# A change to a kernel

A Trainium2 kernel in raw Bass for eight cores. Each change is traced through the code before it is run; then its result is given, and at the end why.

## The inputs

From the reference program:

~~~python
kernel_name = 'mk_vit_tower_cls_d4_tok_img1024_r4_60f518'
~~~

The reference program's inputs, by name, type and shape, before any split over the cores:

~~~text
x: float32 [4, 5, 128, 128]
cls_tok: float32 [1, 1, 256]
L0_tok_W: float32 [320, 256]
L0_tok_gamma: float32 [256]
L0_attn_WQ: float32 [1024, 256]
L0_attn_bQ: float32 [1024]
L0_attn_WK: float32 [1024, 256]
L0_attn_bK: float32 [1024]
L0_attn_WV: float32 [1024, 256]
L0_attn_bV: float32 [1024]
L0_attn_WO: float32 [256, 1024]
L0_attn_bO: float32 [256]
L0_attn_Wg: float32 [1024, 256]
L0_attn_bg: float32 [1024]
L0_attn_alpha_logit: float32 [16, 64]
L0_attn_ln_gamma: float32 [256]
L0_attn_ln_beta: float32 [256]
L0_ffn_w1_shared: float32 [256, 1024]
L0_ffn_w2_shared: float32 [1024, 256]
L0_ffn_w1_routed: float32 [8, 256, 1024]
L0_ffn_w2_routed: float32 [8, 1024, 256]
L0_ffn_w_router: float32 [256, 8]
L1_attn_W_qkv: float32 [3072, 256]
L1_attn_b_qkv: float32 [3072]
L1_attn_W_o: float32 [256, 1024]
L1_attn_b_o: float32 [256]
L1_ffn_Wg: float32 [16, 256]
L1_ffn_W1: float32 [16, 256, 256]
L1_ffn_b1: float32 [16, 256]
L1_ffn_W2: float32 [16, 256, 256]
L1_ffn_b2: float32 [16, 256]
L1_ffn_W3: float32 [16, 256, 256]
L1_ffn_b3: float32 [16, 256]
L2_attn_Wq: float32 [256, 256]
L2_attn_Wk: float32 [256, 256]
L2_attn_Wv: float32 [256, 256]
L2_ffn_classifier_weight: float32 [40, 256]
L2_ffn_e_score_correction_bias: float32 [40]
L2_ffn_gate_up_proj: float32 [40, 256, 256]
L2_ffn_down_proj: float32 [32, 256, 128]
L3_attn_W_in: float32 [256, 1024]
L3_attn_W_delta: float32 [512, 512]
L3_attn_b_delta: float32 [512]
L3_attn_W_B: float32 [512, 16]
L3_attn_W_C: float32 [512, 16]
L3_attn_A_log: float32 [512, 16]
L3_attn_D_param: float32 [512]
L3_attn_W_out: float32 [512, 256]
L3_ffn_gate_w: float32 [8, 256]
L3_ffn_gate_b: float32 [8]
L3_ffn_w1: float32 [8, 1024, 256]
L3_ffn_b1: float32 [8, 1024]
L3_ffn_w2: float32 [8, 256, 1024]
L3_ffn_b2: float32 [8, 256]
~~~

## The kernel

This version passes the check below. Parts that the changes do not touch are left out, as marked.

~~~python
from contextlib import ExitStack
import numpy as np
import concourse.bass as bass
from concourse import mybir
P = 128
D = 256
C = D // P
CORES = 8
B = 4
N = 257
T = N + 1
OWN = 130
PRE = N - OWN
PF = 320
EPS = 1e-5
# ... lines 16 to 18 left out
SCW = SC0 + SC1
EMIN, EMAX = -8, 128
NEXP = EMAX - EMIN + 1
# ... lines 22 to 24 left out
HP = 8
A0_W = 4 * C * P + D + 4 + P
A1_W = 3 * C * P + D + 3 + P
A2_W = QUADS * 2 * C * P
DI, NS, KT = 512, 16, 4
class Ffn:
    def __init__(self, name, units, mt, gated, experts, rows, top, width, ahead, lag, up_load, dn_load):
# ... lines 32 to 37 left out
        self.up_w, self.dn_w = mats * C * mt * P, mt * D
# ... lines 39 to 46 left out
FFNS = [Ffn("f0", 9, 8, False, 8, 9, 2, T, 1, 0, 1, 1), Ffn("f1", 16, 2, True, 16, 16, 4, T, 3, 6, 2, 4),
        Ffn("f2", 32, 1, True, 40, 33, 6, T, 5, 11, 4, 8), Ffn("f3", 8, 8, False, 8, 8, 1, OWN, 1, 0, 1, 1)]
def columns(*parts):
    at, table = 0, {}
    for n, w in parts:
# ... lines 52 to 62 stand in the diff
LOADS += [("a3_in", 0, 2048), ("a3_delta", 0, 2048), ("a3_bcout", 0, 128 + 1024)] + FFNS[3].loads()
PLACE = {(what, which): k for k, (what, which, _) in enumerate(LOADS)}
WR_AT, WR_W = {}, 0
for _f in FFNS:
    WR_AT[_f.name] = WR_W
# ... lines 68 to 70 left out
def build(nc, dram, out):
# ... lines 72 to 78 left out
    with ctx:
        def sb(name, shape, dtype=f32):
            return ctx.enter_context(nc.sbuf_tensor(name, shape, dtype))
        sems = {}
        def sem(name):
            if name not in sems:
                assert len(sems) < 157, sorted(sems)
                sems[name] = ctx.enter_context(nc.semaphore(name))
            return sems[name]
        HT = sb("HT", [P, C, T])
        HO = sb("HO", [P, C, OWN])
        XN = sb("XN", [P, C, T])
        XN2 = sb("XN2", [P, C, T])
        XC = sb("XC", [P, C, T])
        SQ = sb("SQ", [P, C, T])
# ... lines 94 to 99 stand in the diff
        route_vals, route_repl = (sb(f"route_{x}", [P, TILES, EXPERTS + 8]) for x in ("vals", "repl"))
        route_top8, route_red = sb("route_top8", [P, TILES, 8]), sb("route_red", [P, 4, TILES])
        route_grp, route_grpr = (sb(f"route_{x}", [P, TILES, 10]) for x in ("grp", "grpr"))
        cwt = sb("cwt", [P, T])
        ring = sb("ring", [P, RING, RING_W])
        region = (nc.sbuf_base + 31) // 32 * 32
        class Arena:
            def __init__(self, at):
                self.at = at
            def take(self, name, *shape, dtype=f32, rows=P):
                t = nc.alloc_sbuf_tensor_at(name, [P] + list(shape), dtype, offset=region + 4 * self.at)
                self.at += (int(np.prod(shape)) + 7) // 8 * 8
                assert region + 4 * self.at <= nc.sbuf_usable_end, (name, self.at)
                return t[tuple([slice(0, rows)] + [slice(None)] * len(shape))]
        ps = ctx.enter_context(nc.psum_tensor("ps", [P, 8, BANK], f32))
        def const(name):
            a, b = CONSTS[name]
            return consts[:, a:b]
# ... lines 118 to 124 stand in the diff
            return row.unsqueeze(1).broadcast_to([row.shape[0], n, row.shape[1]])
        def raw(what, which=0):
            k = PLACE[what, which]
            return ring[:, k % RING, 0:LOADS[k][2]]
        def loaded(eng, what, which=0):
            k = PLACE[what, which]
# ... lines 131 to 137 stand in the diff
            count = high_count = 0
            def __init__(self, src, dst, ready, w=T, scale=1.0, eps=0, gamma=None, hi=None):
                self.src, self.dst, self.ready, self.parts = src, dst, ready, list(enumerate(parts(w)))
                self.scale, self.eps, self.gamma, self.hi = scale, eps, gamma, hi
                self.n, self.first_high = Norm.count + 1, Norm.high_count + 1
                Norm.count += len(self.parts)
                Norm.high_count += len(self.parts) * (hi is not None)
            def done(self, i=-1):
                return sem("ln_out"), self.n + i % len(self.parts)
            def high(self):
                return sem("ln_hi"), self.first_high + len(self.parts) - 1
            def pe(self, pe):
                pe.wait_ge(*self.ready)
                for i, c in self.parts:
                    for k in range(C):
                        mm = pe.matmul(ps[:, i, 0:c.stop - c.start], mean_mat, self.src[:, k, c], start=(k == 0), stop=(k == C - 1))
                    mm.then_inc(sem("ln_mean"), 1)
                keep_clock(pe, 2)
                for i, c in self.parts:
                    pe.wait_ge(sem("ln_sq"), self.n + i)
                    for k in range(C):
# ... lines 159 to 168 stand in the diff
                    act.activation(SQ[:, 0, c], ps[:, 2 + i, 0:c.stop - c.start], ACT.Ln, bias=epsc[:, self.eps:self.eps + 1], scale=self.scale).then_inc(sem("ln_log"), 1)
                for i, c in self.parts:
                    act.wait_ge(sem("ln_log"), self.n + i)
                    act.activation(SQ[:, 1, c], SQ[:, 0, c], ACT.Exp, scale=-0.5).then_inc(sem("ln_rstd"), 1)
            def scaled(self, dve, to, i, c):
                dve.wait_ge(sem("ln_rstd"), self.n + i)
                rstd = SQ[:, 1, c]
                if self.gamma is None:
                    return dve.tensor_tensor(to[:, :, c], XC[:, :, c], over(rstd, C), ALU.mult)
                for k in range(C):
                    ins = dve.scalar_tensor_tensor(to[:, k, c], XC[:, k, c], self.gamma[:, k:k + 1], rstd, ALU.mult, ALU.mult)
                return ins
            def dve(self, dve):
                for i, c in self.parts:
                    dve.wait_ge(sem("ln_mean"), self.n + i)
                    dve.tensor_tensor(XC[:, :, c], self.src[:, :, c], over(ps[:, i, 0:c.stop - c.start], C), ALU.subtract).then_inc(sem("ln_cent"), 1)
                if self.hi is not None:
                    for i, c in self.parts:
                        self.scaled(dve, self.hi, i, c).then_inc(sem("ln_hi"), 1)
                for i, c in self.parts:
                    self.scaled(dve, self.dst, i, c).then_inc(sem("ln_out"), 1)
        def ready_table(act, func):
            act.activation(epsc[:, 4:5], epsc[:, 0:1], func)
# ... lines 192 to 208 left out
                    mm = pe.matmul(out, w[0], x[1], start=False, stop=(k == len(pairs) - 1))
            return mm
        ar = Arena(floor)
        xt = ar.take("xt", 3, D)
        wtok = ar.take("wtok", 3, D)
# ... lines 214 to 225 stand in the diff
                for k in range(3):
# ... lines 227 to 233 stand in the diff
            dve.memset(epsc[:, 0:1], EPS).then_inc(sem("ln_eps"), 1)
# ... lines 235 to 244 stand in the diff
            dve.wait_ge(*tok_norm.done())
            cls_column(dve).then_inc(sem("h0"), 1)
        n0 = Norm(HT, XN, (sem("h0"), 1), scale=1.0 + EPS, eps=1, gamma=vec("ln_gamma"))
        ar = Arena(floor)
# ... lines 249 to 251 left out
        powt, powr = ar.take("powt", HP, NEXP), ar.take("powr", HP, NEXP)
        lga = ar.take("lga", 4, HP)
# ... lines 254 to 258 left out
        at0 = [ar.take(f"at0{i}", SCW) for i in range(2)]
        vt0 = [ar.take(f"vt0{i}", 2, P) for i in range(2)]
        og0 = ar.take("og0", N)
        rs0 = ar.take("rs0", 2, T)
        lastp, lastv, vl0 = ar.take("lastp", 2), ar.take("lastv", 1), ar.take("vl0", 2)
        E0 = -EMIN
        def R(e):
# ... lines 266 to 271 stand in the diff
                s = n % 2
                pe.wait_ge(sem("pair_wl"), n + 1)
                if n:
                    pe.wait_ge(sem("a0_vg"), n)
# ... lines 276 to 278 left out
                def feature_major(bank, i):
                    for k in range(C):
                        mm = split3(pe, ps[:, bank, 0:T], [x[:, (i * C + k) * P:(i * C + k + 1) * P] for x in w],
# ... lines 282 to 324 left out
            def mix(n):
                pe.wait_ge(sem("pair_vsb"), n + 1)
                if n == HP - 1:
                    keep_clock(pe, 10)
                pe.wait_ge(sem("pair_added"), n + 1)
                pe.matmul(ps[:, 3, 0:1], const("headones"), lastp[:, n % 2:n % 2 + 1], start=True, stop=True).then_inc(sem("a0_last"), 1)
                for h in range(2):
# ... lines 332 to 334 left out
                    mm = pe.matmul(o[:, P:N], v[:, 1, :], at0[h][:, SC0:SCW], start=False, stop=True)
                mm.then_inc(sem("pair_o"), 1)
            def output(n):
                if n == HP - 1:
                    keep_clock(pe, 4)
# ... lines 340 to 344 left out
            keep_clock(pe, 5, bank=6)
            scores(0)
            project(1)
            for n in range(HP):
                mix(n)
                if n + 1 < HP:
                    scores(n + 1)
                output(n)
# ... lines 353 to 380 stand in the diff
            def split(n):
                loaded(act, "a0", n)
                if n >= 2:
                    act.wait_ge(sem("a0_proj"), 2 * n - 2)
# ... lines 385 to 392 stand in the diff
                act.wait_ge(*n0.done(i))
                for k in range(C):
                    ins = act.activation(xs[0][:, k, c], XN[:, k, c], ACT.Identity, bias=vec("ln_beta")[:, k:k + 1])
                ins.then_inc(sem("pair_xh"), 1)
# ... lines 397 to 403 stand in the diff
                act.activation(q0[n % 2], ps[:, 0, 0:N], ACT.Identity, bias=w[:, 1280:1281]).then_inc(sem("a0_q"), 1)
                act.activation(k0[n % 2], ps[:, 1, 0:N], ACT.Identity, bias=w[:, 1281:1282]).then_inc(sem("pair_qk"), 1)
                act.wait_ge(sem("a0_proj"), 2 * n + 2)
                act.activation(g0[n % 2], ps[:, 2, 0:N], ACT.Silu, bias=w[:, 1283:1284]).then_inc(sem("a0_vg"), 1)
# ... lines 408 to 411 left out
            ready_table(act, ACT.Ln)
        def a0_dve(dve):
# ... lines 414 to 417 left out
            n0.dve(dve)
            for i, c in n0.parts:
                dve.wait_ge(*n0.done(i))
                for k in range(C):
                    ins = dve.tensor_scalar(XN2[:, k, c], XN[:, k, c], vec("ln_beta")[:, k:k + 1], None, ALU.add)
                ins.then_inc(sem("a0_xn"), 1)
            for i, c in n0.parts:
                dve.wait_ge(sem("a0_xn"), i + 1)
                dve.wait_ge(sem("pair_xh"), i + 1)
# ... lines 427 to 440 stand in the diff
                bq, bk = (raw("a0", n)[:, 1280 + x:1281 + x] for x in range(2))
                def view(bank, w):
                    return ps[:, bank, 0:2 * P].rearrange("p (a b) -> p a b", b=w)
                def powered(to, x, bias, power):
                    return dve.scalar_tensor_tensor(to, x, bias, power, ALU.add, ALU.mult)
                dve.wait_ge(sem("a0_pow"), n + 1)
                dve.wait_ge(sem("a0_q"), n + 1)
                powered(q16, view(0, 16), bq, over(up[:, E0 - 8:E0 + 8], 16))
                powered(q32, view(0, 64)[:, :, 32:64], bq, over(up[:, E0:E0 + 32], 4))
                dve.wait_ge(sem("pair_qk"), n + 1)
                powered(kB, view(1, 32), bk, over(down[:, R(24):R(24) + 32], 8))
                powered(kA, view(1, 32)[:, :, 0:16], bk, over(down[:, R(8):R(8) + 16], 8))
                dve.tensor_tensor(lastp[:, n % 2:n % 2 + 1], q[:, N - 1:N], k[:, N - 1:N], ALU.mult)
                powered(k32, view(1, 64)[:, :, 0:32], bk, over(down[:, R(32):R(32) + 32], 4)).then_inc(sem("a0_prep"), 1)
            def tokens(n):
# ... lines 456 to 458 left out
                dve.tensor_tensor(vt0[n % 2], ps[:, 7, 0:2 * P].rearrange("p (a b) -> p a b", b=P), over(w[:, 1284:1284 + P], 2), ALU.add)\
                    .then_inc(sem("pair_vsb"), 1)
            def mask(n):
                dve.wait_ge(sem("pair_s"), 2 * n + 2)
                for h in range(2):
                    dve.copy_predicated(at0[h], const("causal").bitcast(u32), ps[:, 4 + h, 0:SCW]).then_inc(sem("a0_at"), 1)
# ... lines 465 to 473 left out
            def add(n):
                dve.wait_ge(sem("pair_y"), n + 1)
                for d in range(C):
                    ins = dve.tensor_tensor(HT[:, d, 0:N], HT[:, d, 0:N], ps[:, 3 + 3 * d, 0:N], ALU.add)
# ... lines 478 to 483 stand in the diff
            for n in range(HP):
                gate(n)
                if n + 2 < HP:
                    split(n + 2)
# ... lines 488 to 495 left out
        def a0_pool(pool):
            for h in range(2):
                pool.memset(at0[h], 0.0).then_inc(sem("a0_zero"), 1)
            for n in range(HP):
                up, down = powt[:, n, :], powr[:, n, :]
                pool.wait_ge(sem("a0_pow"), n + 1)
                pool.wait_ge(sem("a0_q"), n + 1)
                q, k = q0[n % 2], k0[n % 2]
                pool.tensor_tensor(q64, q[:, 0:2 * P].rearrange("p (a b) -> p a b", b=P)[:, :, 64:P], over(up[:, E0:E0 + 64], 2), ALU.mult)
                pool.tensor_tensor(q128, q[:, P:N], up[:, E0:E0 + P + 1], ALU.mult)
                pool.wait_ge(sem("pair_qk"), n + 1)
                pool.tensor_tensor(k64, k[:, 0:2 * P].rearrange("p (a b) -> p a b", b=P)[:, :, 0:64], over(down[:, R(64):R(64) + 64], 2), ALU.mult)
                pool.tensor_tensor(k128, k[:, 0:2 * P].rearrange("p (a b) -> p a b", b=P), over(down[:, R(P):R(P) + P], 2), ALU.mult)\
                    .then_inc(sem("a0_prepg"), 1)
        h_a0 = (sem("pair_added"), HP + 1)
        class Layer:
            steps = preset = 0
            all = []
            def __init__(self, f, src, ready):
# ... lines 515 to 517 left out
                self.norm = Norm(src, XN, ready, w=f.width, hi=xs[0] if f.split else None)
# ... lines 519 to 529 left out
            def sem(self, n):
                return sem(f"ff_{n}")
            def total(self, n):
                f, p = self.f, self.p
                every, plain, split = f.units * f.groups, not f.gated, f.split
                return {"xs": len(parts(f.width)) * split, "wuhi": every * split, "wu": every * split, "wdhi": f.units * f.dn_parts * split, "wd": f.units * f.dn_parts * split,
# ... lines 536 to 542 left out
            def wait(self, eng, n, v):
                if v > 0:
                    eng.wait_ge(*self.at(n, v))
# ... lines 546 to 552 left out
            def logits_pe(self, pe):
# ... lines 554 to 556 left out
                for j, t0 in enumerate(self.tiles):
                    for k in range(C):
                        mm = pe.matmul(ps[:, f.route_bank, j * 40:j * 40 + f.experts], XN[:, k, t0:t0 + P], self.wr[:, k, :], start=(k == 0), stop=(k == C - 1))
                mm.then_inc(self.sem("logits"), 1)
            def turn(self, pe):
                self.wait(pe, "cw", 1)
                for j, t0 in enumerate(self.tiles):
                    mm = pe.transpose(ps[0:self.f.rows, self.f.route_bank + 1, t0:t0 + P], self.cw[:, j, 0:self.f.rows], ident)
# ... lines 565 to 572 left out
            def weight_row(self, eng, u):
                for i, (a, b, tile) in enumerate(self.chunks):
                    if a <= u < b:
                        self.wait(eng, f"rows{i}", 16)
                        return tile[:, u - a, :]
            def hidden(self, pe, u, g):
# ... lines 579 to 585 left out
                for i in range(2):
                    a, m = (i, g) if f.gated else (0, 2 * g + i)
                    for k in range(C):
                        col = ((a * C + k) * f.mt + m) * P
                        if not f.split:
                            mm = pe.matmul(self.bank(u * f.groups + g, i), raw("f3_up", u)[:, col:col + P], XN[:, k, 0:w], start=(k == 0), stop=(k == C - 1))
                            continue
                        mm = split3(pe, self.bank(u * f.groups + g, i), [x[:, col:col + P] for x in self.wu[u % self.slots]],
                                    [x[:, k, 0:w] for x in xs], k == 0, k == C - 1)
                return mm
            def first_hidden(self, pe):
                f, w = self.f, self.f.width
                jobs = []
                for i in range(2):
                    a, m = (i, 0) if f.gated else (0, i)
                    cols = [((a * C + k) * f.mt + m) * P for k in range(C)]
                    jobs.append((self.bank(0, i), [([x[:, c:c + P] for x in self.wu[0]], [x[:, k, 0:w] for x in xs]) for k, c in enumerate(cols)]))
                def low_ready():
                    self.logits_pe(pe)
                    self.wait(pe, "xs", len(parts(w)))
# ... lines 606 to 635 left out
            def tokens_dve(self, dve):
# ... lines 637 to 641 left out
                for i, c in enumerate(parts(w)):
                    dve.wait_ge(*self.norm.done(i))
                    dve.tensor_tensor(xs[1][:, :, c], XN[:, :, c], xs[0][:, :, c].bitcast(f32), ALU.subtract).then_inc(self.sem("xs"), 1)
# ... lines 645 to 678 left out
            def route_act(self, act):
                e = self.f.experts
                if self.p in ("f0", "f2"):
                    self.wait(act, "shifted", 1)
                    act.activation(self.prob[:, :, 0:e], self.lg[:, :, 0:e], ACT.Exp).then_inc(self.sem("prob"), 1)
                if self.p == "f1":
                    self.wait(act, "logits", 1)
                    act.activation(self.lg[:, :, 0:e], self.logits(), ACT.Exp, scale=-1.0).then_inc(self.sem("prob"), 1)
            def route_dve(self, dve):
# ... lines 688 to 690 left out
                scale = spread(red[:, 2, :], e)
# ... lines 692 to 699 left out
                if self.p == "f0":
                    yield from self.normaliser(dve, pr)
                    yield from st(dve, dve.tensor_tensor(value, pr, scale, ALU.mult))
# ... lines 703 to 705 left out
                    last = dve.tensor_tensor(x[:, :, 1:e + 1], x[:, :, 1:e + 1], scale, ALU.mult)
                if self.p == "f1":
# ... lines 708 to 718 left out
                    last = dve.scalar_tensor_tensor(x[:, :, 0:e], x[:, :, 0:e], 2.5, scale, ALU.mult, ALU.mult)
                if self.p == "f2":
                    yield from self.normaliser(dve, pr)
                    yield from st(dve, dve.tensor_tensor(pr, pr, scale, ALU.mult))
                    yield from st(dve, dve.tensor_tensor(value, pr, over(vec("score_b"), nt), ALU.add))
# ... lines 724 to 728 left out
                if self.p == "f3":
                    yield from st(dve, dve.tensor_tensor(value, logits, over(vec("gate_b"), nt), ALU.add))
                    yield from self.top(dve, 1, e, v, r)
                    last = dve.tensor_tensor(x[:, :, 0:e], chosen, value, ALU.not_equal)
# ... lines 733 to 737 left out
        class Gated(Layer):
# ... lines 739 to 752 left out
            def bank(self, G, i):
# ... lines 754 to 765 left out
            def pe(self, pe):
# ... lines 767 to 769 left out
                for s in self.steps_range():
                    o = s - f.lag - 3
                    for g in range(f.groups):
                        G = s * f.groups + g
# ... lines 774 to 781 left out
                keep_clock(pe, 4, bank=0)
            def output(self, pe, o):
# ... lines 784 to 788 left out
                if self.p == "f1" and o == 0:
                    for d in range(C):
                        pe.matmul(ps[:, 4 + d, 0:w], vec("f1_b2")[0:16, d * P:(d + 1) * P], self.cwt, start=True, stop=False)
                fresh, final = o == 0 and self.p != "f1", o == f.units - 1
                for d in range(C):
                    for m in range(f.mt):
                        mm = split3(pe, ps[:, 4 + d, 0:w], [x[:, m * D + d * P:m * D + (d + 1) * P] for x in self.wd[o % 4]],
                                    [x[:, m, :] for x in self.hid[o % 3]], fresh and m == 0, final and m == f.mt - 1)
                mm.then_inc(self.sem("out"), 1)
            def act(self, act):
                f, w = self.f, self.f.width
                self.norm.act(act)
                self.route_act(act)
                for s in self.steps_range():
                    v, l = s - f.lag, s - f.lag - 1
                    if s == f.units:
                        ready_table(act, ACT.Ln)
                    for g in range(f.groups):
                        if g == 0 and 0 <= l < f.units:
                            self.wait(act, "raws", l + 1)
                            self.wait(act, "out", l - 2)
                            act.copy(self.hid[l % 3][0], self.prod[l % len(self.prod)]).then_inc(self.sem("hi"), 1)
                        if s < f.units:
                            G = s * f.groups + g
                            self.wait(act, "hps", G + 1)
                            self.wait(act, "raw", G - 1)
                            bias = vec("f1_b1")[:, s * f.mt + g:s * f.mt + g + 1] if self.p == "f1" else 0.0
                            act.activation(self.sig[G % 2], self.bank(G, 0), ACT.Silu, bias=bias).then_inc(self.sem("sig"), 1)
                        if s + f.ahead < f.units:
                            self.high_up(act, s + f.ahead, g)
                        if (s, g) == self.out_at:
                            self.rows_out(act)
                        if (s, g) == self.in_at:
                            self.rows_in(act)
                        if g:
                            continue
                        if 0 <= v < f.units:
                            self.high_dn(act, v, 0)
            def dve(self, dve):
# ... lines 828 to 833 left out
                for s in self.steps_range():
                    v, l = s - f.lag, s - f.lag - 2
                    for g in range(f.groups):
# ... lines 837 to 843 left out
                        if s < f.units:
                            G = s * f.groups + g
                            self.wait(dve, "sig", G + 1)
                            self.wait(dve, "hid", s - len(self.prod) + 1)
                            x, q = self.bank(G, 1), self.prod[s % len(self.prod)][:, g, :]
                            if self.p == "f1":
                                ins = dve.scalar_tensor_tensor(q, x, vec("f1_b3")[:, s * f.mt + g:s * f.mt + g + 1], self.sig[G % 2], ALU.add, ALU.mult)
# ... lines 851 to 868 left out
                dve.tensor_tensor(HT[:, :, :], HT[:, :, :], ps[:, 4:6, 0:w], ALU.add).then_inc(self.sem("added"), 1)
            def pool(self, pool):
                f = self.f
                for v in range(f.units):
# ... lines 873 to 875 left out
                    pool.tensor_tensor(q, q, over(cwb, f.groups), ALU.mult).then_inc(self.sem("raws"), 1)
                    if self.p == "f2" and v == 24:
                        pool.tensor_tensor(XC[:, :, :], XN[:, :, :], over(self.weight_row(pool, f.units), C), ALU.mult).then_inc(self.sem("zero"), 1)
                        self.wait(pool, "zero", 1)
                        pool.tensor_tensor(HT[:, :, :], HT[:, :, :], XC[:, :, :], ALU.add).then_inc(self.sem("zero"), 1)
        class Plain(Layer):
            def place(self, ar):
# ... lines 883 to 891 left out
                if p == "f0":
                    self.chunks = [(0, 2, SQ[:, :, :]), (2, 4, XC[:, :, :]), (4, f.rows, ar.take(f"{p}rows", f.rows - 4, w))]
                else:
                    self.chunks = [(0, f.rows, ar.take(f"{p}rows", f.rows, w))]
            def bank(self, G, i):
# ... lines 897 to 907 left out
            def pe(self, pe):
# ... lines 909 to 911 left out
                def unit_hidden(u):
                    for g in range(f.groups):
                        G = u * f.groups + g
# ... lines 915 to 918 left out
                def outputs(u):
                    bank = self.out_bank(u)
# ... lines 921 to 925 left out
                    for d in range(C):
                        if u == 0 and d == 1:
                            self.turn(pe)
                        for m in range(f.mt):
                            col, first, last = m * D + d * P, m == 0, m == f.mt - 1
                            out = ps[:, bank + d, 0:w]
                            if d == 0 and m % 2 == 0:
                                G = u * f.groups + m // 2 + 1
# ... lines 934 to 950 left out
            def act(self, act):
                f, w = self.f, self.f.width
                self.norm.act(act)
                if f.split:
                    self.route_act(act)
                for u in range(f.units):
                    for g in range(f.groups):
                        G = u * f.groups + g
                        self.wait(act, "hps", G + 1)
                        if f.split:
                            self.wait(act, "hid", G - 2)
                            act.activation(self.raw[G % 3], self.bank_pair(G), ACT.Silu).then_inc(self.sem("sig"), 1)
                        else:
                            self.wait(act, "out", u - 1)
                            for i in range(2):
                                m = 2 * g + i
                                ins = act.activation(self.hid[u % 2][0][:, m, :], self.bank(G, i), ACT.Relu,
                                                     bias=vec("f3_b1")[:, u * f.mt + m:u * f.mt + m + 1])
                            ins.then_inc(self.sem("sig"), 1)
                        if f.split and u + 1 < f.units:
                            self.high_up(act, u + 1, g)
                        if f.split:
                            self.high_dn(act, u, g)
                        if (u, g) == (1, f.groups - 1):
                            self.rows_out(act)
                        if (u, g) == (2, 0):
                            self.rows_in(act)
                if f.split:
                    ready_table(act, ACT.Ln)
                    self.wait(act, "out", f.units - 1)
            def dve(self, dve):
# ... lines 982 to 987 left out
                def scale(u):
# ... lines 989 to 994 left out
                            ins = dve.scalar_tensor_tensor(o[:, d, :], x[:, d, :], vec("f3_b2")[:, u * C + d:u * C + d + 1], k, ALU.add, ALU.mult)
# ... lines 996 to 1002 left out
                for u in range(f.units):
# ... lines 1004 to 1007 left out
                    for g in range(f.groups):
                        G = u * f.groups + g
# ... lines 1010 to 1054 left out
        def a1_pe(pe):
# ... lines 1056 to 1085 left out
            def mix(n):
                pe.wait_ge(sem("pair_added"), HP + 1 + n + 1)
# ... lines 1088 to 1145 left out
        def a1_dve(dve):
# ... lines 1147 to 1157 left out
            dve.tensor_copy(hide_query, const("hide_query")).then_inc(sem("a1_hide"), 1)
            for c in range(C):
                h = HT[:, c, 0:N]
                dve.tensor_scalar(h, h, vec("bO1")[:, c:c + 1], None, ALU.add).then_inc(sem("a1_bias"), 1)
            dve.wait_ge(sem("a1_bias"), C)
            dve.sem_inc(sem("pair_added"), 1)
# ... lines 1164 to 1187 left out
            def add(n):
# ... lines 1189 to 1191 left out
                ins.then_inc(sem("pair_added"), 1)
# ... lines 1193 to 1209 left out
        h_a1 = (sem("pair_added"), HP + 1 + HP + 1)
# ... lines 1211 to 1229 left out
        def a2_pe(pe):
# ... lines 1231 to 1241 left out
            def project(j):
# ... lines 1243 to 1246 left out
                for i in range(2):
                    for k in range(C):
                        col = ((2 * j + i) * C + k) * P
# ... lines 1250 to 1328 left out
            for j in range(QUADS):
                for x in range(4):
# ... lines 1331 to 1334 left out
                    if x == 3 and j % 2:
                        if j == QUADS - 1:
                            keep_clock(pe, 4, bank=0)
                        final(j // 2)
            keep_clock(pe, 6, bank=0)
        def a2_act(act):
            n2.act(act)
            def projected(j):
                b = 4 + 2 * (j % 2)
                act.wait_ge(sem("a2_proj"), 2 * j + 1)
                act.activation(q2[j], ps[:, b, 0:N], ACT.Copy, scale=QS)
                act.wait_ge(sem("a2_proj"), 2 * j + 2)
                act.activation(k2[j], ps[:, b + 1, 0:N], ACT.Identity, bias=const("k_one")).then_inc(sem("a2_qk"), 1)
            def exps(u):
# ... lines 1349 to 1353 left out
                act.activation(pt2[j % 2][:, t, 2 * p:2 * p + 2, :], ps[:, b:b + 2, 0:N], ACT.Exp).then_inc(sem("a2_e"), 1)
# ... lines 1355 to 1366 left out
            act.activation(pl2, ps[0:HEADS, 7, 0:N], ACT.Exp).then_inc(sem("a2_el"), 1)
# ... lines 1368 to 1373 left out
        def a2_dve(dve):
            n2.dve(dve)
            def taken_values():
                dve.wait_ge(sem("a2_vps"), 1)
                dve.wait_ge(sem("a2_zero"), 4)
                for t in range(2):
                    dve.tensor_copy(vt2[:, t, :, 0:ONE], ps[:, 0, t * D:(t + 1) * D].rearrange("p (h x) -> p h x", x=16))
                own_head = ident[0:HEADS, 0:HEADS]
                dve.tensor_copy(vr2[:, :, ONE], own_head)
                dve.tensor_tensor(vr2[:, :, 0:ONE], ps[0:HEADS, 1, 0:D].rearrange("p (h x) -> p h x", x=16), spread(own_head, 16), ALU.mult).then_inc(sem("a2_vsb"), 1)
            def last_token(j):
                dve.wait_ge(sem("a2_qk"), j + 1)
                heads = const("block16")[:, j * HEADS:(j + 1) * HEADS]
# ... lines 1387 to 1391 left out
            def lowered(j):
                dve.wait_ge(sem("a2_ql"), j + 1)
                dve.wait_ge(sem("a2_ml"), 1)
                dve.scalar_tensor_tensor(q2[j][:, N - 1:N], const("k_one"), ml2[:, j:j + 1], q2[j][:, N - 1:N], ALU.mult, ALU.add)
                dve.wait_ge(sem("a2_t"), j + 1)
                dve.tensor_tensor(q2[j][:, 0:N - 1], q2[j][:, 0:N - 1], ps[:, 4 + j, 0:N - 1], ALU.add).then_inc(sem("a2_qm"), 1)
            def add(c):
# ... lines 1399 to 1403 left out
                dve.tensor_tensor(HT[:, c, 0:N], HT[:, c, 0:N], zo2, ALU.add).then_inc(sem("a2_taken"), 1)
# ... lines 1405 to 1433 left out
        f2 = Gated(FFNS[2], HT, h_a2)
        XP = XN2
        n3 = Norm(HT, XP, f2.done())
# ... lines 1437 to 1455 left out
        wo3 = raw("a3_bcout")[:, KT * 2 * NS:KT * 2 * NS + KT * D].rearrange("p (k d) -> p k d", d=D)
# ... lines 1457 to 1473 left out
        def a3_pe(pe):
# ... lines 1475 to 1504 left out
            def spread_c(j):
# ... lines 1506 to 1508 left out
                for i in range(2):
                    n = 2 * j + i
                    mm = pe.matmul(c_out(j)[:, i * OWN:(i + 1) * OWN], ident[:, n:n + 1].broadcast_to([P, P]), ct3, start=True, stop=True)
                mm.then_inc(sem("a3_cps"), 1)
            def turn_du(ct):
                pe.wait_ge(sem("a3_du"), ct + 1)
                for t in range(2):
                    mm = pe.transpose(dt_out[:, t * P:(t + 1) * P], du3[:, ct, 1 + t * P:1 + (t + 1) * P], ident)
# ... lines 1517 to 1533 left out
            def total(q):
# ... lines 1535 to 1539 left out
                for i in range(rows):
                    mm = pe.matmul(y_out(ct), ident, hb3[q % HB][:, i, kept], start=(j == 0 and i == 0), stop=(j == PAIRS - 1 and i == rows - 1))
# ... lines 1542 to 1574 left out
            keep_clock(pe, 4, bank=7)
            for d in range(C):
                output(KT - 1, d)
        def a3_act(act):
            n3.act(act)
            act.activation(a3e, vec("A_log"), ACT.Exp).then_inc(sem("a3_ae"), 1)
# ... lines 1581 to 1586 left out
            ready_table(act, ACT.Exp)
            def softplus(m):
                e, b = ab3[:, m, :], vec("b_delta")[:, m:m + 1]
# ... lines 1590 to 1594 left out
                act.activation(e, e, ACT.Exp, scale=-1.0).then_inc(sem("a3_sp"), 1)
                act.wait_ge(sem("a3_sp"), 2 * m + 1)
                act.activation(e, e, ACT.Ln, bias=1.0).then_inc(sem("a3_sp"), 1)
            def decays(q):
# ... lines 1599 to 1602 left out
                for i in range(2):
                    col = ct * NS + 2 * j + i
                    e = act.activation(dA3[q % DA][:, i, :], d3[:, ct, 1:N], ACT.Exp, scale=a3c[:, col:col + 1])
# ... lines 1606 to 1628 left out
        def a3_dve(dve):
            n3.dve(dve)
            dve.wait_ge(*n3.done())
            dve.tensor_copy(XN[:, :, 0:OWN], XP[:, :, 0:OWN]).then_inc(sem("a3_xp"), 1)
            first = const("first").bitcast(u32).rearrange("p (c t) -> p c t", t=OWN)
            dve.wait_ge(sem("a3_xp"), 1)
            dve.copy_predicated(XP[:, :, own], first, XN[:, :, 0:OWN]).then_inc(sem("a3_xp"), 1)
            dve.tensor_copy(HO[:, :, :], HT[:, :, own]).then_inc(sem("a3_ho"), 1)
            dve.wait_ge(sem("a3_ho"), 1)
            dve.copy_predicated(HO[:, :, :], first, HT[:, :, 0:OWN]).then_inc(sem("a3_ho"), 1)
# ... lines 1639 to 1649 left out
            def diagonals(j):
                n = slice(2 * j, 2 * j + 2)
                dve.scalar_tensor_tensor(dg3[:, 0, n, :], over(ident, 2), const("late"), spread(bt_out[0][:, n], P), ALU.mult, ALU.mult).then_inc(sem("a3_dg_low"), 1)
                dve.tensor_tensor(dg3[:, 1, n, :], over(ident, 2), spread(bt_out[1][:, n], P), ALU.mult).then_inc(sem("a3_dg_low"), 1)
# ... lines 1654 to 1665 left out
            def finish(ct):
# ... lines 1667 to 1669 left out
                dve.scalar_tensor_tensor(y, u3[:, ct, own], vec("D_param")[:, ct:ct + 1], y_out(ct), ALU.mult, ALU.add).then_inc(sem("a3_yd"), 1)
# ... lines 1671 to 1673 left out
            dve.tensor_scalar(d3[:, 0, :], delta_out, vec("b_delta")[:, 0:1], 0.0, ALU.add, ALU.max).then_inc(sem("a3_pre"), 1)
# ... lines 1675 to 1678 left out
            dve.tensor_scalar(bt3[:, 0, :], bt_out[0], const("late"), None, ALU.mult).then_inc(sem("a3_bt"), 1)
            dve.tensor_copy(bt3[:, 1, :], bt_out[1]).then_inc(sem("a3_bt"), 1)
            diagonals(0)
            dve.tensor_scalar(b03, b0_out, const("carry"), None, ALU.mult).then_inc(sem("a3_b0"), 1)
# ... lines 1683 to 1703 left out
        def a3_pool(pool):
            def diagonals(j):
                n = slice(2 * j, 2 * j + 2)
                for t in range(2):
                    pool.tensor_tensor(dg3[:, t, n, :], over(ident, 2), spread(bt3[:, t, n], P), ALU.mult).then_inc(sem("a3_dg_high"), 1)
# ... lines 1709 to 1738 left out
        def source(k):
            what, u, _ = LOADS[k]
            return dram["w_" + what][u]
        block = ctx.enter_context(nc.Block())
        @block.sync
# ... lines 1744 to 1749 stand in the diff
            sp.wait_ge(*f3.done())
            sp.dma_start(out.rearrange("(c p) t -> p c t", p=P), HO[:, :, :]).then_inc(sem("stored"), 16)
            sp.wait_ge(sem("stored"), 16)
        @block.tensor
        def _(pe):
            tok_pe(pe)
            tok_norm.pe(pe)
# ... lines 1757 to 1759 left out
            f1.pe(pe)
            a2_pe(pe)
            f2.pe(pe)
            a3_pe(pe)
            f3.pe(pe)
# ... lines 1765 to 1771 stand in the diff
            f1.act(act)
            a2_act(act)
            f2.act(act)
            a3_act(act)
            f3.act(act)
        @block.vector
        def _(dve):
            tok_dve(dve)
            tok_norm.dve(dve)
# ... lines 1781 to 1798 left out
def constants(core):
    out = np.zeros((P, CONST_W), np.float32)
    r = np.arange(P)
    def put(name, v):
# ... lines 1803 to 1812 stand in the diff
    token = np.concatenate([r, r])[None]
    put("hide_key", token > step)
    put("hide_query", np.where(token <= step, -BIG, 0.0))
    un = np.zeros((P, 2, 64))
# ... lines 1817 to 1820 left out
    put("unpad", un.reshape(P, -1))
    put("k_one", r[:, None] % 32 == 16)
    put("block16", np.concatenate([H4 * j + r[:, None] // 32 == np.arange(16)[None] for j in range(QUADS)], 1))
    put("first", 1.0 - core % 2)
    put("carry", core % 2)
    put("late", np.where(r[:, None] + 1 < PRE, core % 2, 1))
    return out
def by_part(a):
    a = np.asarray(a)
    return np.ascontiguousarray(a.reshape((-1, P) + a.shape[1:]).swapaxes(0, 1))
def pack(*parts):
    return np.concatenate([np.asarray(p, np.float32).reshape(P, -1) for p in parts], 1)
def in_loads(n, units):
    return np.stack([pack(*units[k:k + n]) for k in range(0, len(units), n)])
def layouts(i):
    i = {k: np.asarray(v) for k, v in i.items()}
    a = {}
    x = i["x"].reshape(B, 5, 16, 8, 16, 8).transpose(0, 2, 4, 1, 3, 5).reshape(B, D, PF)
    patches = [by_part(np.concatenate([x[b].T, np.zeros((3 * P - PF, D), np.float32)])) for b in range(B)]
    a["wtok"] = by_part(np.concatenate([i["L0_tok_W"], np.zeros((3 * P - PF, D), np.float32)]))
    def col(v):
        return by_part(v.reshape(-1))
    b2 = np.zeros((P, D), np.float32)
    b2[0:16] = i["L1_ffn_b2"]
    a["vecs"] = pack(col(i["cls_tok"]), col(i["L0_tok_gamma"]), col(i["L0_attn_ln_gamma"]), col(i["L0_attn_ln_beta"]),
# ... lines 1846 to 1852 stand in the diff
        pairs.append(pack(*[by_part(i["L0_attn_W" + n][rows].T) for n in ("Q", "K", "g", "V")],
                          i["L0_attn_WO"][:, rows].T, *[col(i["L0_attn_b" + n][rows]) for n in ("Q", "K", "V", "g")],
                          np.repeat(i["L0_attn_bV"][None, rows], P, 0)))
    a["w_a0"] = np.stack(pairs)
    w, bq = i["L1_attn_W_qkv"].reshape(1024, 3, D), i["L1_attn_b_qkv"].reshape(1024, 3)
    pairs = []
    for m in range(HP):
        rows = slice(m * P, (m + 1) * P)
        pairs.append(pack(*[by_part(w[rows, n].T) for n in range(3)], i["L1_attn_W_o"][:, rows].T,
                          *[col(bq[rows, n]) for n in range(3)], np.repeat(bq[None, rows, 2], P, 0)))
    a["w_a1"] = np.stack(pairs)
    quads = []
    for m in range(QUADS):
        for n in "qk":
            wt = np.zeros((D, 4, 32), np.float32)
            wt[:, :, 0:16] = i["L2_attn_W" + n][64 * m:64 * m + 64].T.reshape(D, 4, 16)
            quads.append(by_part(wt.reshape(D, P)))
    a["w_a2"] = pack(*quads)[None]
    a["w_a2v"] = pack(by_part(i["L2_attn_Wv"].T))[None]
    a["w_f0_up"] = np.stack([pack(by_part(m)) for m in [i["L0_ffn_w1_shared"], *i["L0_ffn_w1_routed"]]])
    a["w_f0_dn"] = np.stack([pack(by_part(m)) for m in [i["L0_ffn_w2_shared"], *i["L0_ffn_w2_routed"]]])
# ... lines 1874 to 1878 left out
    a["w_f3_up"] = np.stack([pack(by_part(i["L3_ffn_w1"][e].T)) for e in range(8)])
    a["w_f3_dn"] = np.stack([pack(by_part(i["L3_ffn_w2"][e].T)) for e in range(8)])
    a["wr"] = np.concatenate([by_part(m) for m in (i["L0_ffn_w_router"], i["L1_ffn_Wg"].T, i["L2_ffn_classifier_weight"].T, i["L3_ffn_gate_w"].T)], 2)
    a["w_a3_in"] = pack(by_part(i["L3_attn_W_in"]))[None]
    a["w_a3_delta"] = pack(by_part(i["L3_attn_W_delta"]))[None]
    a["w_a3_bcout"] = pack(by_part(np.concatenate([i["L3_attn_W_B"], i["L3_attn_W_C"]], 1)), by_part(i["L3_attn_W_out"]))[None]
    return a, patches
def kernel(**inputs):
# ... lines 1887 to 1890 left out
    for core in range(CORES):
        arrays = dict(shared, xt=patches[core // 2], consts=constants(core))
        maps.append({f"in_{n}": v for n, v in arrays.items()})
    dram = {n[3:]: nc.dram_tensor(n, v.shape, mybir.dt.float32, kind="ExternalInput").ap() for n, v in maps[0].items()}
    out = nc.dram_tensor("out_0", (D, OWN), mybir.dt.float32, kind="ExternalOutput").ap()
    build(nc, dram, out)
    r = run_bass_kernel_spmd(nc, maps, core_ids=list(range(CORES)))
    halves = [np.asarray(r.results[core]["out_0"]).T for core in range(CORES)]
    return np.stack([np.concatenate([halves[2 * b], halves[2 * b + 1][2 * OWN - N:]]) for b in range(B)])
~~~

## The check

Each version is built for the chip and then run in the instruction-level simulator with its race detector on. The run must end, and the outputs must be finite and agree with the reference within bounds. A version can fail by a data race, a semaphore race, a deadlock, NaN or inf, wrong values, a read of memory that it has not written, or a refusal by the build. The simulator fills memory that was never written with NaN and refuses most reads of bytes that still belong to an earlier tile.

## Change 1, to the kernel above

~~~diff
--- before.py
+++ after.py
@@ -52,11 +52,12 @@
         table[n] = (at, at + w)
         at += w
     return table, at
-CONSTS, CONST_W = columns(("ident", P), ("mean", P), ("headones", P), ("expo", NEXP), ("expo_r", NEXP), ("causal", SCW),
+CONSTS, CONST_W = columns(("ident", P), ("headones", P), ("causal", SCW),
                           ("hide_key", 2 * P), ("hide_query", 2 * P), ("unpad", 2 * 64), ("block16", QUADS * 16), ("k_one", 1), ("first", C * OWN), ("carry", 1), ("late", 1))
 VECS, VEC_W = columns(("cls", C), ("tok_gamma", C), ("ln_gamma", C), ("ln_beta", C), ("bO0", C), ("bO1", C), ("alpha", 8),
                       ("b_delta", 4), ("A_log", 64), ("D_param", 4), ("gate_b", 8), ("score_b", 40),
-                      ("f1_b1", 32), ("f1_b3", 32), ("f1_b2", D), ("f3_b1", 64), ("f3_b2", 16))
+                      ("f1_b1", 32), ("f1_b3", 32), ("f1_b2", D), ("f3_b1", 64), ("f3_b2", 16),
+                        ("expo", NEXP), ("expo_r", NEXP))
 LOADS = [("a0", n, A0_W) for n in range(HP)] + FFNS[0].loads()
 LOADS += [("a1", n, A1_W) for n in range(HP)] + FFNS[1].loads()
 LOADS += [("a2v", 0, C * D), ("a2", 0, A2_W)] + FFNS[2].loads()
@@ -94,6 +95,7 @@
         consts = sb("consts", [P, CONST_W])
         vecs = sb("vecs", [P, VEC_W])
         epsc = sb("epsc", [P, 5])
+        mean_sb = sb("mean_sb", [P, P])
         wr_all = sb("wr_all", [P, C, WR_W])
         TILES, EXPERTS = 3, 40
         route_lg, route_prob, route_cw = (sb(f"route_{x}", [P, TILES, EXPERTS + 1]) for x in ("lg", "prob", "cw"))
@@ -118,7 +120,7 @@
         def vec(name):
             a, b = VECS[name]
             return vecs[:, a:b]
-        ident, mean_mat = const("ident"), const("mean")
+        ident, mean_mat = const("ident"), mean_sb[:, :]
         def spread(col, w):
             return col.unsqueeze(2).broadcast_to([col.shape[0], col.shape[1], w])
         def over(row, n):
@@ -131,7 +133,7 @@
             eng.wait_ge(sem(f"ring{k % RING}"), 16 * (k // RING + 1))
         def parts(w):
             return [slice(0, w // 2), slice(w // 2, w)] if w > OWN else [slice(0, w)]
-        def keep_clock(pe, n, x=ident, bank=7):
+        def keep_clock(pe, n, x=mean_mat, bank=7):
             for _ in range(n):
                 pe.matmul(ps[:, bank, 0:P], x, x, start=True, stop=True)
         class Norm:
@@ -159,10 +161,12 @@
                         mm = pe.matmul(ps[:, 2 + i, 0:c.stop - c.start], mean_mat, SQ[:, k, c], start=(k == 0), stop=(k == C - 1))
                     mm.then_inc(sem("ln_var"), 1)
                 keep_clock(pe, 6)
-            def act(self, act):
+            def act(self, act, between=None):
                 for i, c in self.parts:
                     act.wait_ge(sem("ln_cent"), self.n + i)
                     act.activation(SQ[:, :, c], XC[:, :, c], ACT.Square).then_inc(sem("ln_sq"), 1)
+                if between:
+                    between()
                 act.wait_ge(sem("ln_eps"), 4)
                 for i, c in self.parts:
                     act.wait_ge(sem("ln_var"), self.n + i)
@@ -214,12 +218,13 @@
         def tok_load(eng):
             eng.dma_start(xt, dram["xt"]).then_inc(sem("tok_x"), 16)
             eng.dma_start(wtok, dram["wtok"]).then_inc(sem("tok_w"), 16)
+            eng.dma_start(vecs[:, :], dram["vecs"]).then_inc(sem("vecs_in"), 16)
+        def const_load(eng):
             eng.dma_start(consts[:, :], dram["consts"]).then_inc(sem("const_in"), 16)
-            eng.dma_start(vecs[:, :], dram["vecs"]).then_inc(sem("vecs_in"), 16)
             eng.dma_start(wr_all[:, :, :], dram["wr"]).then_inc(sem("wr_in"), 16)
         def tok_pe(pe):
             pe.wait_ge(sem("tok_zero"), 1)
-            keep_clock(pe, 9, XC[:, 0, 0:P])
+            keep_clock(pe, 9)
             pe.wait_ge(sem("tok_x"), 16)
             pe.wait_ge(sem("tok_w"), 16)
             for d in range(C):
@@ -227,7 +232,6 @@
                     r = min(P, PF - k * P)
                     mm = pe.matmul(ps[:, 2 + d, 0:D], wtok[0:r, k, d * P:(d + 1) * P], xt[0:r, k, :], start=(k == 0), stop=(k == 2))
             mm.then_inc(sem("tok_ps"), 1)
-            pe.wait_ge(sem("const_in"), 16)
         def cls_column(dve):
             return dve.tensor_copy(HT[:, :, 0], vec("cls"))
         def tok_dve(dve):
@@ -235,10 +239,13 @@
             dve.memset(epsc[:, 1:2], EPS * EPS).then_inc(sem("ln_eps"), 1)
             dve.memset(epsc[:, 2:3], EPS * RMS_EPS).then_inc(sem("ln_eps"), 1)
             dve.memset(epsc[:, 3:4], 1.0).then_inc(sem("ln_eps"), 1)
+            dve.memset(mean_mat, 1.0 / D).then_inc(sem("tok_zero"), 1)
+            dve.memset(HT[:, :, 0:1], 0.0).then_inc(sem("tok_h"), 1)
             dve.memset(HT[:, :, N:T], 0.0).then_inc(sem("tok_h"), 1)
-            dve.memset(XC[:, 0, 0:P], 0.0).then_inc(sem("tok_zero"), 1)
+            dve.memset(ps[:, 4:6, 0:SCW], 0.0).then_inc(sem("pair_added"), 1)
+            dve.wait_ge(sem("tok_ps"), 1)
+            dve.tensor_copy(HT[:, :, 1:N], ps[:, 2:4, 0:D]).then_inc(sem("tok_h"), 1)
             dve.wait_ge(sem("vecs_in"), 16)
-            cls_column(dve).then_inc(sem("tok_h"), 1)
             decay_dve(dve)
         tok_norm = Norm(HT, HT, (sem("tok_h"), 3), gamma=vec("tok_gamma"))
         def tok_cls(dve):
@@ -266,6 +273,7 @@
             return EMAX - e
         def a0_pe(pe):
             n0.pe(pe)
+            pe.wait_ge(sem("const_in"), 16)
             keep_clock(pe, 3)
             pe.wait_ge(sem("pair_xh"), 2)
             def project(n):
@@ -353,28 +361,27 @@
                 if n + 2 < HP:
                     project(n + 2)
         def decay_act(act):
+            act.wait_ge(sem("ln_eps"), 4)
+            ready_table(act, ACT.Ln)
             act.wait_ge(sem("a0_lg"), 2)
             act.activation(lga[:, 1, :], lga[:, 0, :], ACT.Exp).then_inc(sem("a0_lga"), 1)
             act.wait_ge(sem("a0_lga"), 1)
             act.activation(lga[:, 2, :], lga[:, 1, :], ACT.Ln, bias=1.0).then_inc(sem("a0_lga"), 1)
+        def first_powers(act):
             act.wait_ge(sem("a0_lg"), 4)
-            act.wait_ge(sem("const_in"), 16)
-            powers(act, range(2))
+            powers(act, range(1))
         def powers(act, pairs):
             for m in pairs:
-                act.activation(powt[:, m, :], const("expo"), ACT.Exp, scale=lga[:, 3, m:m + 1])
-                act.activation(powr[:, m, :], const("expo_r"), ACT.Exp, scale=lga[:, 3, m:m + 1]).then_inc(sem("a0_pow"), 1)
+                act.activation(powt[:, m, :], vec("expo"), ACT.Exp, scale=lga[:, 3, m:m + 1])
+                act.activation(powr[:, m, :], vec("expo_r"), ACT.Exp, scale=lga[:, 3, m:m + 1]).then_inc(sem("a0_pow"), 1)
         def decay_dve(dve):
             dve.tensor_scalar(lga[:, 0, :], vec("alpha"), -1.0, None, ALU.mult).then_inc(sem("a0_lg"), 1)
             dve.wait_ge(sem("a0_lg"), 1)
             dve.tensor_tensor(lga[:, 0, :], lga[:, 0, :], vec("alpha"), ALU.min).then_inc(sem("a0_lg"), 1)
             dve.tensor_scalar(lga[:, 3, :], vec("alpha"), 0.0, None, ALU.min).then_inc(sem("a0_lg"), 1)
-            dve.wait_ge(sem("tok_ps"), 1)
-            dve.tensor_copy(HT[:, :, 1:N], ps[:, 2:4, 0:D]).then_inc(sem("tok_h"), 1)
             dve.wait_ge(sem("a0_lga"), 2)
             dve.wait_ge(sem("a0_lg"), 3)
             dve.tensor_tensor(lga[:, 3, :], lga[:, 3, :], lga[:, 2, :], ALU.subtract).then_inc(sem("a0_lg"), 1)
-            dve.memset(ps[:, 4:6, 0:SCW], 0.0).then_inc(sem("pair_added"), 1)
         def copies_dve(dve):
             dve.wait_ge(sem("const_in"), 16)
         def a0_act(act):
@@ -385,8 +392,8 @@
                 act.copy(wh[n % 2], raw("a0", n)[:, 0:3 * C * P]).then_inc(sem("pair_wh"), 1)
             split(0)
             split(1)
-            powers(act, range(2, 4))
-            n0.act(act)
+            powers(act, range(1, 2))
+            n0.act(act, lambda: powers(act, range(2, 3)))
             for i, c in n0.parts:
                 act.activation(rs0[:, 0, c], ps[:, 2 + i, 0:c.stop - c.start], ACT.Ln, bias=epsc[:, 0:1]).then_inc(sem("a0_log"), 1)
             for i, c in n0.parts:
@@ -397,7 +404,7 @@
             for i, c in n0.parts:
                 act.wait_ge(sem("a0_log"), i + 1)
                 act.activation(rs0[:, 1, c], rs0[:, 0, c], ACT.Exp, scale=-0.5).then_inc(sem("a0_rstd"), 1)
-            powers(act, range(4, HP))
+            powers(act, range(3, HP))
             for n in range(HP):
                 w = raw("a0", n)
                 act.wait_ge(sem("a0_proj"), 2 * n + 1)
@@ -427,14 +434,14 @@
                 dve.tensor_tensor(xs[1][:, :, c], XN2[:, :, c], xs[0][:, :, c].bitcast(f32), ALU.subtract).then_inc(sem("pair_xl"), 1)
             split(1)
             copies_dve(dve)
-            for i, c in n0.parts:
-                dve.wait_ge(sem("a0_rstd"), i + 1)
-                dve.tensor_tensor(XN[:, :, c], XC[:, :, c], over(rs0[:, 1, c], C), ALU.mult).then_inc(sem("a0_xr"), 1)
-            dve.wait_ge(sem("a0_xr"), 2)
-            for c in range(C):
-                dve.scalar_tensor_tensor(HT[:, c, 0:N], XN[:, c, 0:N], vec("bO0")[:, c:c + 1], HT[:, c, 0:N], ALU.add, ALU.add).then_inc(sem("a0_res"), 1)
-            dve.wait_ge(sem("a0_zero"), 2)
-            dve.wait_ge(sem("a0_res"), C)
+            def residual():
+                for i, c in n0.parts:
+                    dve.wait_ge(sem("a0_rstd"), i + 1)
+                    dve.tensor_tensor(XN[:, :, c], XC[:, :, c], over(rs0[:, 1, c], C), ALU.mult).then_inc(sem("a0_xr"), 1)
+                dve.wait_ge(sem("a0_xr"), 2)
+                for c in range(C):
+                    dve.scalar_tensor_tensor(HT[:, c, 0:N], XN[:, c, 0:N], vec("bO0")[:, c:c + 1], HT[:, c, 0:N], ALU.add, ALU.add).then_inc(sem("a0_res"), 1)
+                dve.wait_ge(sem("a0_res"), C)
             def prep(n):
                 up, down = powt[:, n, :], powr[:, n, :]
                 q, k = q0[n % 2], k0[n % 2]
@@ -478,6 +485,8 @@
                 ins.then_inc(sem("pair_added"), 1)
             prep(0)
             tokens(0)
+            residual()
+            dve.wait_ge(sem("a0_zero"), 2)
             mask(0)
             prep(1)
             tokens(1)
@@ -1744,6 +1753,8 @@
         def _(sp):
             tok_load(sp)
             for k, (_, _, words) in enumerate(LOADS):
+                if k == 2:
+                    const_load(sp)
                 if k >= RING:
                     sp.wait_ge(*freed(k - RING))
                 sp.dma_start(ring[:, k % RING, 0:words], source(k)).then_inc(sem(f"ring{k % RING}"), 16)
@@ -1765,7 +1776,7 @@
         @block.scalar
         def _(act):
             decay_act(act)
-            tok_norm.act(act)
+            tok_norm.act(act, lambda: first_powers(act))
             a0_act(act)
             f0.act(act)
             a1_act(act)
@@ -1803,10 +1814,7 @@
         a, b = CONSTS[name]
         out[:, a:b] = v
     put("ident", np.eye(P))
-    put("mean", 1.0 / D)
     put("headones", r[:, None] // 64 == r[None, :] // 64)
-    put("expo", np.arange(EMIN, EMAX + 1)[None])
-    put("expo_r", np.arange(EMAX, EMIN - 1, -1)[None])
     seen = np.concatenate([np.arange(N)[None] >= r[:, None], np.arange(P, N)[None] >= r[:, None] + P], 1)
     put("causal", seen)
     step = np.concatenate([np.broadcast_to(r % 64 + 64 * x, (P, P)).T for x in range(2)], 1)
@@ -1846,7 +1854,8 @@
                      col(i["L0_attn_bO"]), col(i["L1_attn_b_o"]), col(i["L0_attn_alpha_logit"]), col(i["L3_attn_b_delta"]),
                      by_part(i["L3_attn_A_log"]), col(i["L3_attn_D_param"]),
                      np.repeat(i["L3_ffn_gate_b"][None], P, 0), np.repeat(i["L2_ffn_e_score_correction_bias"][None], P, 0),
-                     col(i["L1_ffn_b1"]), col(i["L1_ffn_b3"]), b2, col(i["L3_ffn_b1"]), col(i["L3_ffn_b2"]))
+                     col(i["L1_ffn_b1"]), col(i["L1_ffn_b3"]), b2, col(i["L3_ffn_b1"]), col(i["L3_ffn_b2"]),
+                     *[np.repeat(x[None], P, 0) for x in (np.arange(EMIN, EMAX + 1), np.arange(EMAX, EMIN - 1, -1))])
     pairs = []
     for m in range(HP):
         rows = slice(m * P, (m + 1) * P)
~~~

### Trace

1. Hunks in order.
- `CONSTS` loses `mean`, `expo`, `expo_r`; `VECS` gains the last two at its end.
- New `mean_sb` [128,128]; `mean_mat` and the default `x` of `keep_clock` point to it.
- `Norm.act` takes a callback `between`.
- `vecs` loads early; `consts` and `wr_all` move to `const_load`, issued at k == 2.
- The PE wait on `const_in` moves from `tok_pe` to after `n0.pe`.
- `tok_dve` is reordered: the `mean_mat` memset carries `tok_zero`, HT column 0 is zeroed, and the memset of banks 4 and 5 and the copy from banks 2 and 3 come earlier.
- `decay_act` gains a table warm-up and loses its `const_in` wait; the powers are issued as 0 / 1 / 2 / 3..7.
- The residual moves behind `tokens(0)`, and the `a0_zero` wait goes with it.
- The host packing follows.

2. Layout and space. NEXP = 128+8+1 = 137. `consts` shrinks by 128+274 = 402 words, 1608 bytes. `vecs` grows by 274 words, 1096 bytes, and `mean_sb` takes 512. The net is 0 bytes, so the arena start does not grow. The host appends `arange(-8,129)` and its reverse after `f3_b2`, each repeated to [128,137], in the order of `VECS`. The three removed `put` calls match the removed columns.

3. `mean_mat`. Is it written before PE reads it? `dve.memset(mean_mat, 1.0 / D).then_inc(sem("tok_zero"), 1)` is now the only printed `tok_zero` increment, and PE starts with `pe.wait_ge(sem("tok_zero"), 1)` ahead of `keep_clock(pe, 9)`. All later Norm matmuls follow on PE. It is f32 in SBUF, as the former const slice was, and 1/256 is the former value. The removed XC memset fed only the old warm-up; `tok_norm.dve` writes XC before ACT squares it.

4. `tok_h`. Norm waits for 3. The increments are now the memset of column 0, the memset of N:T, and the copy of 1:N: three, on one engine, covering all 258 columns. Does a zero column 0 give NaN? Mean 0 and variance 0 give Ln(0 + 1e-5), which is finite, and XC is 0. Afterwards `dve.wait_ge(*tok_norm.done())` precedes `cls_column(dve)`, whose increment is `h0`; n0 waits for it. So the class value still enters n0.

5. PSUM in the token phase. The memset of `ps[:, 4:6, 0:SCW]` is now concurrent with PE, which writes bank 7 in the warm-up and banks 2 and 3 for the tokens. The banks are disjoint. DVE then waits `tok_ps` ≥ 1 before it reads banks 2 and 3; PE next writes banks 0 and 1 only after `tok_h` 3, which contains that copy, and banks 2 and 3 only after `ln_sq`. The Trainium skill's PSUM page makes same-bank, same-quadrant overlap of two engines an error; none occurs here. `pair_added` still receives its first count of 1 from this memset.

6. Wait cycle between ACT and DVE. ACT waits `ln_eps` 4, which comes from the first four DVE memsets, and then `a0_lg` 2. DVE reaches that after `tok_ps` and `vecs_in`, neither of which needs ACT. ACT gives `a0_lga` 2; DVE gives `a0_lg` 4, then runs `tok_norm.dve`. ACT squares on `ln_cent`, then calls `first_powers`, whose wait on `a0_lg` 4 was met by an earlier DVE instruction. DVE waits `ln_rstd` only after that. No cycle forms. `ready_table` reads `epsc[:, 0:1]`, which is covered by `ln_eps` 4.

7. Powers. `range(1)`, `range(1, 2)`, `range(2, 3)` and `range(3, HP)` yield 0 to 7 once each, with `a0_pow` rising 1..8 in pair order. Consumers wait n+1. Does ACT read `vecs` without a wait? `a0_lg` 4 follows DVE's `vecs_in` wait, and that orders the expo columns too. `powt` might overlap `xt` or `wtok` in the arena, both starting at `floor`; `a0_lg` 4 still follows `tok_ps`, after PE's last read of them. The `lga` writes, formerly before `tok_ps`, now follow it.

8. Late `consts`. PE: `tok_norm.pe` and `n0.pe` use only `mean_mat`, and the wait stands right before `keep_clock(pe, 3)` and all uses of `headones` or `ident`. DVE: `copies_dve` waits `const_in` before `mask` reads `causal`. ACT no longer waits itself; its printed a0 operands are `vecs`, `raw`, `XN` and PSUM. Its later `k_one` read follows PE's `a2_proj`, and PE has passed `const_in`. `wr_all` keeps its `wr_in` increment; its wait is in lines left out. On SP, `const_load` comes ahead of any ring wait at k == 2.

9. Residual move. DVE now runs prep(0), tokens(0), residual. Could PE need the residual first? The printed waits use `a0_prep`, `pair_vsb` and `pair_added`; `pair_added` 1 dates from step 5. `a0_rstd` comes from ACT before its pair loop, so it is satisfied without DVE's pair work. XN is overwritten after DVE's wait on `pair_xh`, so ACT's reads are over. HT is written, then `a0_res` 2 is waited, before any `add`. `a0_zero` 2 is waited before `mask(0)`, the first DVE access to `at0`; `tokens(0)` writes `vt0`.

10. Might prep(0) write over XC, which the residual still reads? The declarations in lines 254 to 258 are left out, so an alias of `q16` or `kB` cannot be excluded in print. Pool's outputs `q64` and `k64` were never ordered against the residual, so an alias there would already be unordered in the passing code. The printed `vt0`, `rs0` and `lastp` are arena takes. No printed line shows an overlap.

11. n0's callback. `powers(act, range(2, 3))` sits between Square and Ln and writes only `powt`/`powr` row 2. SQ is untouched, and `ln_var` does not depend on it. PE's next writes to banks 2 and 3 still follow `pair_xh` 2, issued after ACT's extra Ln reads.

12. Weighing. The riskiest new access is the delayed residual's read of XC and write of XN and HT; `a0_rstd`, `a0_xr` 2 and `a0_res` 2 close its printed orderings. The early `mean_mat` read is closed by `tok_zero`, the expo read by `a0_lg` 4. The forecast is that the version passes, with the unseen prep buffers as the remaining doubt.

Verdict before the run: it passes the check (chance of passing: 88 in 100).

### Result

The version passed the check.

## Why change 1 passed

A near version failed with a data race:

~~~text
RaceCondition: Single-core race (core 0)
READ(vecs) without proper synchronization with prior op WRITE(vecs) that updates vecs_in to 16, but this READ only waited on vecs_in >= 0. The prior op is SDMA packets on HWDGE queue of SP (qSPDynamicHW) engines 0,1,2,3,4,5,6,7,8,9,10,11,12,13,14,15 (#2 on engine 0).
Prior Instruction I-251 :  SP DMACopy out=[dt.float32@vecs_set:[[814, 128], [1, 814]]] in=[dt.float32@in_vecs_set:[[814, 128], [1, 814]]] queue=qSPDynamicHW mode=Copy oob_is_err=True cce_op=AluOpType.bypass single_packet=False ant_dge_precooked=True  update:S[vecs_in]+=16
[cut]
~~~

From that version to this one:

~~~diff
--- before.py
+++ after.py
@@ -246,4 +246,5 @@
             dve.wait_ge(sem("tok_ps"), 1)
             dve.tensor_copy(HT[:, :, 1:N], ps[:, 2:4, 0:D]).then_inc(sem("tok_h"), 1)
+            dve.wait_ge(sem("vecs_in"), 16)
             decay_dve(dve)
         tok_norm = Norm(HT, HT, (sem("tok_h"), 3), gamma=vec("tok_gamma"))
~~~

The riskiest point is the first read of `vecs`. The change issues that load third on SP, removes `cls_column(dve)` from in front of `decay_dve(dve)`, and stores the exponent rows in `vecs`. `decay_dve` begins by reading `vec("alpha")`.

What keeps this right is `dve.wait_ge(sem("vecs_in"), 16)`, now the last line before the call. The wait on `tok_ps` could not replace it: PE reaches that increment after `tok_x` and `tok_w`, which cover the two earlier loads only. The DMA page of the Trainium skill states that sharing an engine or queue does not order a DMA's read or write after an earlier DMA's write and that only the full semaphore count means the data landed.

The near version differs by that one wait. Its message says a READ of `vecs` had waited only on `vecs_in >= 0` against I-251, whose row is 814 words, the new `VEC_W`. The message does not name the reader; likely it is the first read of `alpha` on VectorE.

The same wait serves ScalarE, which has none of its own in the printed lines: `first_powers` waits on `a0_lg` 4, and VectorE raises that count only behind the wait. The deciding rule comes from the message and the skill page together. No chip run is shown.

The trace in hindsight. The forecast was right. Steps 6 and 7 decided it: VectorE passes `vecs_in` before `decay_dve`, and `a0_lg` 4 carries that order to ScalarE.

Step 7 is false in "The lga writes, formerly before `tok_ps`": of the four VectorE writes, three stood before that wait, and the subtraction stood after it. Step 8 is false in "its printed a0 operands are `vecs`, `raw`, `XN` and PSUM": `lga`, `XC`, `SQ`, `rs0` and `epsc` are printed too, though none lies in `consts`. Step 9 is false in "The printed waits use `a0_prep`, `pair_vsb` and `pair_added`": only the increment of `a0_prep` is printed, any wait on it stands in left-out lines, and PE's printed waits in a0 also use `const_in`, `pair_xh`, `pair_wl` and `a0_vg`.

Step 10 rested on left-out declarations, step 8 on left-out lines for the `wr_in` wait. The pass settles both doubts in the simulator only.

To carry over. When a load or its first reader is moved, check that the reader's engine waits for that load's own full count, since a count from earlier loads on the same queue does not cover it; follow that wait to every other engine that relies on it.
